# A change to a kernel

A Trainium2 kernel in raw Bass. Each change is traced through the code before it is run; then its result is given, and at the end why.

## The inputs

From the reference program:

~~~python
kernel_name = 'mk_perceiver_d2_seqx_r4_59ca26'
~~~

The reference program's inputs, by name, type and shape:

~~~text
x: float32 [4, 256, 256]
ctx_1024: float32 [4, 4096, 256]
mask_BxSxS2_ik1: int32 [4, 256, 4096]
L0_xattn_Wq: float32 [1024, 256]
L0_xattn_bq: float32 [1024]
L0_xattn_Wk: float32 [1024, 256]
L0_xattn_bk: float32 [1024]
L0_xattn_Wv: float32 [1024, 256]
L0_xattn_bv: float32 [1024]
L0_xattn_Wo: float32 [256, 1024]
L0_xattn_bo: float32 [256]
L0_attn_in_w: float32 [1024, 256]
L0_attn_conv_w: float32 [512, 1, 4]
L0_attn_conv_b: float32 [512]
L0_attn_xproj_w: float32 [48, 512]
L0_attn_dt_w: float32 [512, 16]
L0_attn_dt_b: float32 [512]
L0_attn_A_log: float32 [512, 16]
L0_attn_D: float32 [512]
L0_attn_out_w: float32 [256, 512]
L0_ffn_norm_gamma: float32 [256]
L0_ffn_slot_norm_gamma: float32 [256]
L0_ffn_slot_embeds: float32 [8, 128, 256]
L0_ffn_w1: float32 [8, 256, 1024]
L0_ffn_b1: float32 [8, 1024]
L0_ffn_w2: float32 [8, 1024, 256]
L0_ffn_b2: float32 [8, 256]
L1_xattn_Wq: float32 [256, 256]
L1_xattn_bq: float32 [256]
L1_xattn_Wk: float32 [256, 256]
L1_xattn_bk: float32 [256]
L1_xattn_Wv: float32 [256, 256]
L1_xattn_bv: float32 [256]
L1_xattn_Wo: float32 [256, 256]
L1_xattn_bo: float32 [256]
L1_attn_Wq: float32 [256, 256]
L1_attn_bq: float32 [256]
L1_attn_Wk: float32 [256, 256]
L1_attn_bk: float32 [256]
L1_attn_Wv: float32 [256, 256]
L1_attn_bv: float32 [256]
L1_attn_Wo: float32 [256, 256]
L1_attn_bo: float32 [256]
L1_ffn_w_gate: float32 [768, 256]
L1_ffn_w_up: float32 [768, 256]
L1_ffn_w_down: float32 [256, 768]
~~~

## The kernel

This version passes the check below. Parts that the changes do not touch are left out, as marked.

~~~python
from collections import namedtuple
from contextlib import ExitStack
import concourse.bass as bass
from concourse import mybir
F32 = mybir.dt.float32
F32R = mybir.dt.float32r
BF16 = mybir.dt.bfloat16
I32 = mybir.dt.int32
ALU = mybir.AluOpType
ACT = mybir.ActivationFunctionType
AX = mybir.AxisListType
P = 128
BANK = 512
B = 4
S = 256
D = 256
S2 = 4096
KD = D // P
QT = S // P
# ... lines 20 to 22 left out
XN_DH = 16
XN_HEADS = 4
XN_GROUPS = D // XN_DH // XN_HEADS
# ... lines 26 to 31 left out
class Kernel:
    def __init__(self, nc, ctx, dram, out):
        self.nc, self.ctx, self.dram, self.out = nc, ctx, dram, out
        self.pe, self.act, self.dve, self.pool, self.sp = nc.tensor, nc.scalar, nc.vector, nc.gpsimd, nc.sync
    def sb(self, name, shape, dt=F32, scope=None, side=None):
        return (scope or self.ctx).enter_context(self.nc.sbuf_tensor(name, shape, dt, side=side))
    def sems(self, prefix, names, scope=None):
        names = names.split()
        return namedtuple(prefix, names)(*(self.semaphore(f"{prefix}_{n}", scope) for n in names))
    def sem_row(self, prefix, n, scope=None):
        return [self.semaphore(f"{prefix}{i}", scope) for i in range(n)]
    def semaphore(self, name, scope=None):
        if scope is None:
            return self.ctx.enter_context(self.nc.semaphore(name))
        scope.append(self.nc.alloc_semaphore(name=name))
# ... lines 47 to 49 left out
    k.PS = k.ctx.enter_context(k.nc.psum_tensor("psum", [P, 8, BANK], F32))
    k.ident = k.sb("identity", [P, P])
# ... lines 52 to 56 left out
    k.stats = k.sb("ln_stats", [P, NT, 6])
    k.mv = k.sb("ln_mean_var", [P, NT, 2])
    k.std = k.sb("ln_std", [P, NT])
    k.rstd = k.sb("ln_rstd", [P, NT])
# ... lines 61 to 79 left out
        last = k.dve.bn_aggr(k.mv[:, t, :], k.stats[:, t, :])
# ... lines 81 to 113 left out
        last = k.pe.matmul(out, l, r, start=(n == 0), stop=(n == len(terms) - 1))
# ... lines 115 to 118 left out
def wide_tiles(k, scope):
    def sb(name, shape, dt=F32):
        return k.sb("xw_" + name, shape, dt, scope)
# ... lines 122 to 128 left out
    first = [t["ctxN"][:, c, :, :].rearrange("p j d -> p (j d)").rearrange("p (k s) -> p k s", k=KD)
# ... lines 130 to 140 left out
    t["neg"], t["total"], t["rinv"] = sb("neg_max", [P, NT]), sb("sum", [P, NT]), sb("rsum", [P, NT])
# ... lines 142 to 151 left out
    sp, d = k.sp, k.dram
# ... lines 153 to 201 left out
def wide_pe(k, t, s, ctxT_in, ctxN_in):
    pe, PS, HK = k.pe, k.PS, XW_HK
# ... lines 204 to 218 left out
    def turn(i, c):
        half = c // 2 + 4 * i
# ... lines 221 to 223 left out
        for j in range(JC):
            at = c * BANK + j * P
# ... lines 226 to 265 left out
        for col, left, right in ((c, t["wk"], t["bq"]), (KD + c, t["wq"], t["bk"])):
# ... lines 267 to 271 left out
    for half in range(TOK // BANK):
# ... lines 273 to 309 left out
    act, PS, d = k.act, k.PS, k.dram
# ... lines 311 to 340 left out
    for half in range(TOK // BANK):
# ... lines 342 to 363 left out
def wide_dve(k, t, s, ctxT_in, ctxN_in):
    dve, PS, HK = k.dve, k.PS, XW_HK
# ... lines 366 to 382 left out
        dve.tensor_reduce(t["neg"][:, i:i + 1], t["peaks"][:, i % 2, :], AX.X, ALU.max, negate=True).then_inc(s.neg, 1)
    def reciprocal_sum(i):
        dve.wait_ge(s.exp, XW_PIECES * (i + 1))
        dve.tensor_reduce(t["total"][:, i:i + 1], t["sums"][:, i % 2, :], AX.X, ALU.add).then_inc(s.total, 1)
        dve.wait_ge(s.total, i + 1)
        dve.reciprocal(t["rinv"][:, i:i + 1], t["total"][:, i:i + 1]).then_inc(s.rinv, 1)
# ... lines 389 to 424 left out
        last = dve.tensor_scalar(t["bvB"][:, h, :], k.ones[:], t["bv"][:, h:h + 1], None, ALU.mult)
# ... lines 426 to 437 left out
    for half in range(TOK // BANK):
# ... lines 439 to 491 left out
    def sb(name, shape, dt=F32):
        return k.sb("ctx_" + name, shape, dt, scope)
# ... lines 494 to 507 left out
        self.step, self.at = step, 0
# ... lines 509 to 514 left out
    sp, d = k.sp, k.dram
# ... lines 516 to 550 left out
def context_pe(k, t, sems, banks):
    s, kp, kr, ks = sems
    pe, PS = k.pe, k.PS
# ... lines 554 to 565 left out
    def values(i, pair):
        if i:
            pe.wait_ge(s.vc, 2 * i - 1 + pair)
        for j in range(2):
            at = (2 * pair + j) * P
# ... lines 571 to 619 left out
MX_DI, MX_N, MX_RANK, MX_TAPS = 512, 16, 16, 4
MX_DT, MX_PAD = MX_DI // P, MX_TAPS - 1
MX_HALF = 2 * S
MX_NQ = 2
# ... lines 624 to 644 left out
    def sb(name, shape, dt=F32):
        return k.sb("mx_" + name, shape, dt, scope)
# ... lines 647 to 667 left out
    sp, d = k.sp, k.dram
    sp.dma_start(t["in_w"], d["L0_attn_in_wT"].rearrange("(k p) n -> p k n", p=P)).then_inc(s.in_w, 16)
    sp.wait_ge(s.clear, 3)
    for at in (0, MX_COPY):
# ... lines 672 to 683 left out
        half, m, q = mx_unit(i)
# ... lines 685 to 697 left out
def mixer_pe(k, t, s, ct, cs):
    pe, PS, DT = k.pe, k.PS, MX_DT
# ... lines 700 to 704 left out
        for half in range(2):
# ... lines 706 to 718 left out
    for half in range(2):
# ... lines 720 to 725 left out
        half, m = c // DT, c % DT
# ... lines 727 to 735 left out
    def spread(half, q):
        for j in range(2 * MX_NQ):
            r = 2 * MX_NQ * (half * MX_NU + q) + j
            row = MX_RANK + q * MX_NQ + j // 2 + MX_N * (j % 2)
# ... lines 740 to 787 left out
    act, PS, DT, d = k.act, k.PS, MX_DT, k.dram
# ... lines 789 to 795 left out
        for half in range(2):
# ... lines 797 to 799 left out
        for half in range(2):
# ... lines 801 to 828 left out
        half, m = c // DT, c % DT
# ... lines 830 to 833 left out
        half, m = c // DT, c % DT
# ... lines 835 to 858 left out
        half, m, q = mx_unit(i)
# ... lines 860 to 881 left out
    dve, PS, DT = k.dve, k.PS, MX_DT
# ... lines 883 to 894 left out
    for half in range(2):
# ... lines 896 to 920 left out
        half, m, q = mx_unit(i)
# ... lines 922 to 929 left out
        half, m, q = mx_unit(i)
# ... lines 931 to 951 left out
        half, m, q = mx_unit(i)
# ... lines 953 to 1003 left out
    def sb(name, shape, dt=F32):
        return k.sb("moe_" + name, shape, dt, scope)
# ... lines 1006 to 1021 left out
def moe_sems(k, clear):
    return k.sems("moe", "slots gamma b1 b2 w1 w2 w1h w1l w2h w2l sq root norm sn st_pe st_dve st_act "
                         "lpe lneg lexp frec filled tpe tcopy gpe shi go hpe gelu hhi hlo", clear)
def moe_sp(k, t, s):
    sp, d = k.sp, k.dram
# ... lines 1027 to 1036 left out
    def load_b2(e):
        if e:
            sp.wait_ge(s.go, me_out(e - 1, B - 1) + 1)
# ... lines 1040 to 1062 left out
def moe_pe(k, t, s):
    pe, PS = k.pe, k.PS
# ... lines 1065 to 1076 left out
        for half in range(2):
# ... lines 1078 to 1087 left out
    def fill_turned(e):
        pe.wait_ge(s.filled, B * (e + 1))
# ... lines 1090 to 1149 left out
def moe_act(k, t, s):
    act, PS, d = k.act, k.PS, k.dram
    def logits():
        return PS[:, 0:2, :].rearrange("p a n -> p (a n)")
    def split_w1(e):
# ... lines 1155 to 1157 left out
        act.copy(t["w1"][:, 0, :, :], t["w1_raw"][:]).then_inc(s.w1h, 1)
    def split_w2(e):
        act.wait_ge(s.w2, 16 * (e + 1))
        if e:
            act.wait_ge(s.gpe, me_out(e - 1, B - 1) + 1)
        act.copy(t["w2"][:, 0, :, :], t["w2_raw"][:]).then_inc(s.w2h, 1)
# ... lines 1164 to 1183 left out
    for kind, tiles in enumerate((t["slots"], k.Y)):
        for i in range(NT):
            if kind:
                act.wait_ge(k.ln.y, 2 * NT + i + 1)
            if kind + i:
                act.wait_ge(s.sq, kind * NT + i)
            act.activation(t["square"], tiles[:, i, :], ACT.Square,
                           accum_out=t["norms"][:, kind, i:i + 1]).then_inc(s.sq, 1)
    act.wait_ge(s.sq, 2 * NT)
    act.activation(t["norms"][:], t["norms"][:], ACT.Sqrt).then_inc(s.root, 1)
    for kind, dst in enumerate((t["slotsT"], k.YT)):
        for g in range(NT // 4):
            act.wait_ge(s.st_pe, 4 * kind + KD * g + 2)
            act.copy(dst[:, 1, 4 * g * P:4 * (g + 1) * P], PS[:, 4 * kind + KD * g + 1, :]).then_inc(s.st_act, 1)
# ... lines 1198 to 1215 left out
def moe_dve(k, t, s):
    dve, PS = k.dve, k.PS
    def logits():
        return PS[:, 0:2, :].rearrange("p a n -> p (a n)")
    def fill_weights(e):
# ... lines 1221 to 1224 left out
        dve.reciprocal(t["fill_r"][:, e, :], t["fill_sum"][:, e, :]).then_inc(s.frec, 1)
        dve.wait_ge(s.frec, e + 1)
        for b in range(B):
            f = t["fill"][:, e % 2, b * S:(b + 1) * S]
            dve.tensor_scalar(f, f, t["fill_r"][:, e, b:b + 1], None, ALU.mult).then_inc(s.filled, 1)
# ... lines 1230 to 1234 left out
    def turned(n, dst):
        dve.wait_ge(s.tpe, n + 1)
        dve.tensor_copy(dst, PS[:, 4 + n % 2, :].rearrange("p (j q) -> p j q", j=4)).then_inc(s.tcopy, 1)
# ... lines 1238 to 1252 left out
    def hidden(e):
        if e:
            dve.wait_ge(s.gpe, me_out(e - 1, B - 1) + 1)
# ... lines 1256 to 1262 left out
    def output(e, b):
# ... lines 1264 to 1266 left out
        dve.tensor_tensor(t["EO"][:, e, b, :], PS[:, 6 + use % 2, 0:D], t["b2"][:], ALU.add).then_inc(s.go, 1)
    norm_dve(k, 2)
    dve.wait_ge(s.root, 1)
# ... lines 1270 to 1272 left out
    dve.reciprocal(t["norms"][:], t["norms"][:]).then_inc(s.norm, 1)
    dve.wait_ge(s.norm, 2)
    dve.tensor_scalar(t["norms"][:], t["norms"][:], float(D) ** 0.5, None, ALU.mult).then_inc(s.norm, 1)
    dve.wait_ge(s.norm, 3)
    for kind, (tiles, weight) in enumerate(((t["slots"], t["slot_gamma"]), (k.Y, t["gamma"]))):
        for i in range(NT):
            dve.scalar_tensor_tensor(tiles[:, i, :], tiles[:, i, :], t["norms"][:, kind, i:i + 1], weight, ALU.mult,
                                     ALU.mult).then_inc(s.sn, 1)
    for kind, dst in enumerate((t["slotsT"], k.YT)):
        for g in range(NT // 4):
            dve.wait_ge(s.st_pe, 4 * kind + KD * g + 1)
            dve.tensor_copy(dst[:, 0, 4 * g * P:4 * (g + 1) * P], PS[:, 4 * kind + KD * g, :]).then_inc(s.st_dve, 1)
# ... lines 1285 to 1311 left out
XN_PAIRS = XN_HEADS // 2 * XN_GROUPS
XN_W = 32
XN_KT = S2 // P
XN_STEPS = XN_KT // 2
XN_VW = XN_DH + 1
XN_VPAD = XN_W - XN_VW
XN_HALF = P // 2
XN_SHIFT = 2 * XN_DH
XN_LOW = XN_SHIFT + 2
XN_ROWS = XN_LOW + XN_DH
XN_KEY_ROWS = ((0, 0), (XN_DH, 1), (XN_LOW, 0))
XN_QUERY_ROWS = ((0, 0), (XN_DH, 0), (XN_LOW, 1))
XN_SCALE = XN_DH ** -0.5
XN_N = B * XN_PAIRS
XN_TOP = CH * QT
XN_LEAD = 6
XN_KSLOTS, XN_KHALVES = 4, 2
XN_EXP_BANK, XN_EXP_BANKS, XN_ACC = 4, 3, 7
XN_MIX_NORM, XN_MIX_QUERY, XN_MIX_TILES = 3 * ME_E, 3 * ME_E + 2, 6
XN_MIX_FROM = {6: 0, 7: ME_E + 3}
XN_MIXED, XN_NORM_2 = {8: 6, 19: 7}, 3
XN_USE = {}
def narrow_before(n, step):
# ... lines 1335 to 1356 stand in the diff
        for step in range(XN_STEPS):
            uses += narrow_before(n, step) + [("exp", n, step, a) for a in range(2)]
    XN_USE.update((use, r) for r, use in enumerate(uses + XN_LAST))
narrow_numbers()
def narrow_bank(*use):
    return XN_EXP_BANK + XN_USE[use] % XN_EXP_BANKS
XN_LATE = 24 * S
def narrow_mix_bank(i):
    return 3 if i in (1, 3, 5) else XN_ACC
def narrow_rows(a, first=0, last=XN_ROWS):
    return slice(a * XN_HALF + first, a * XN_HALF + last)
def narrow_load_keys(k, there, tile, n, half):
    b, pair = n // XN_PAIRS, n % XN_PAIRS
    cols = slice(half * S2 // XN_KHALVES, (half + 1) * S2 // XN_KHALVES)
    k.sp.wait_ge(k.ctx_sems[3][2 * pair // XN_PAIRS], 32 * CH * (b + 1))
    for a in range(2):
        head = slice((2 * pair + a) * XN_DH, (2 * pair + a + 1) * XN_DH)
        for at, word in XN_KEY_ROWS:
            k.sp.dma_start(tile[narrow_rows(a, at, at + XN_DH), cols], k.K_words[word, b, head, cols]).then_inc(there, 16)
def narrow_early(k, scope, s):
    k.xn_keys = k.sb("xn_k_words", [P, S2], F32, scope, "right")
    k.xn_keys_in = k.sem_row("xn_keys0_", XN_KHALVES)
    for there in (s.w1h, s.w1l, s.w2h, s.w2l):
        k.sp.wait_ge(there, ME_E)
    for half in range(XN_KHALVES):
        narrow_load_keys(k, k.xn_keys_in[half], k.xn_keys, 0, half)
def narrow_tiles(k, scope):
    def sb(name, shape, dt=F32):
        return k.sb("xn_" + name, shape, dt, scope)
    t = {"wq": sb("wq", [P, KD, D]), "bq": sb("bq", [P, KD]), "wo": sb("wo", [P, KD, D]),
         "bo": sb("bo", [P, D]), "bv": sb("bv", [P, KD]), "bvB": sb("bv_all_columns", [P, KD, P]),
         "row": sb("row_constant", [P, D]), "qx": sb("q_whole", [P, KD, S]), "qw": sb("q_words", [P, 2, KD, S], F32R),
         "Q": sb("q_stack", [P, 2, XN_PAIRS, S], F32R),
# ... lines 1390 to 1410 stand in the diff
    def spread_queries(b):
        for word in range(2):
            if word:
                sp.wait_ge(s.qlo, b + 1)
            else:
                sp.wait_ge(s.taken, XN_USE["query", b] + 1)
            sp.dma_start(Qd[word, b].rearrange("(c p) s -> p c s", p=P), t["qw"][:, word, :, :].bitcast(F32)).then_inc(
                s.q_out, 16)
        sp.wait_ge(s.q_out, 32 * (b + 1))
        if b >= 2:
            sp.wait_ge(s.made, XN_USE["exp", XN_PAIRS * (b - 1) - 1, XN_STEPS - 1, 1] + 1)
        for at, word in XN_QUERY_ROWS:
            for a in range(2):
                sp.dma_start(t["Q"][narrow_rows(a, at, at + XN_DH), b % 2, :, :].bitcast(F32),
                             Qd[word, b].rearrange("(r a i) s -> a i r s", a=2, i=XN_DH)[a]).then_inc(s.q_in, 16)
    def load_values(n):
# ... lines 1427 to 1432 stand in the diff
            sp.dma_start(tile[rows, :].rearrange("p (c n) -> p c n", n=P),
                         k.ones[rows, None, :].to_broadcast([XN_LOW - XN_SHIFT, S2 // P, P])).then_inc(s.k_ones, 16)
    sp.dma_start(t["wq"][:], d["L1_xattn_WqT"].rearrange("(k p) n -> p k n", p=P)).then_inc(s.wq, 16)
    sp.dma_start(t["bq"][:], d["L1_xattn_bq"]).then_inc(s.wq, 16)
    sp.dma_start(t["wo"][:], d["L1_xattn_WoT"].rearrange("(k p) n -> p k n", p=P)).then_inc(s.weights, 16)
    sp.dma_start(t["bv"][:], d["L1_xattn_bv"]).then_inc(s.weights, 16)
    sp.dma_start(t["bo"][:], d["L1_xattn_bo"].rearrange("(a d) -> a d", a=1).partition_broadcast(P)).then_inc(
        s.weights, 16)
    load_values(0)
    spread_queries(0)
    for n in range(1, XN_KSLOTS):
        load_keys(n, 0)
        load_keys(n, 1)
        if n == 1:
            load_values(1)
    sp.wait_ge(s.mixed, NT)
    ffn_weights_sp(k)
    causal_early_sp(k)
    for n in range(XN_N):
        if n + 2 < XN_N:
            sp.wait_ge(s.sum, XN_STEPS * (n + 1))
            load_values(n + 2)
        if n % XN_PAIRS == 2 and n // XN_PAIRS + 1 < B:
            spread_queries(n // XN_PAIRS + 1)
        if n + XN_KSLOTS < XN_N:
# ... lines 1458 to 1463 stand in the diff
    def query(b):
        pool.wait_ge(s.taken, XN_USE["query", b] + 1)
        if b:
            pool.wait_ge(s.q_out, 32 * b)
        pool.tensor_tensor(t["qw"][:, 1, :, :], t["qx"][:], t["qw"][:, 0, :, :].bitcast(F32), ALU.subtract
                           ).then_inc(s.qlo, 1)
    def zeros(b):
        if b >= 2:
            pool.wait_ge(s.made, XN_USE["exp", XN_PAIRS * (b - 1) - 1, XN_STEPS - 1, 1] + 1)
        for a in range(2):
            rows = narrow_rows(a, XN_SHIFT, XN_LOW)
            pool.tensor_copy(t["Q"][rows, b % 2, :, :].rearrange("p r s -> p (r s)"),
                             k.zero[rows, 0:1].to_broadcast([XN_LOW - XN_SHIFT, XN_PAIRS * S])).then_inc(s.zeros, 1)
            pool.wait_ge(s.zeros, 2 * b + a + 1)
    def words(m):
        pool.wait_ge(s.neg, m + 1)
        if m:
            pool.wait_ge(s.made, XN_USE["shift", m - 1] + 1)
        pool.tensor_copy(t["neg_words"][:, :, 0], t["neg"][:, m % 2, :]).then_inc(s.words, 1)
# ... lines 1483 to 1496 stand in the diff
    zeros(1)
    query(0)
    pool.wait_ge(s.weights, 48)
    for c in range(KD):
        last = pool.tensor_scalar(t["bvB"][:, c, :], k.ones[:], t["bv"][:, c:c + 1], None, ALU.mult)
    last.then_inc(s.wide, 1)
    words(0)
    for n in range(XN_N):
# ... lines 1505 to 1516 stand in the diff
        if n + 1 < XN_N:
            words(n + 1)
        if 1 <= n <= NT:
# ... lines 1520 to 1526 stand in the diff
    K, Q = [tile[:].bitcast(F32R) for tile in t["K"]], t["Q"]
    def free(*use):
        if XN_USE[use] >= XN_EXP_BANKS:
            pe.wait_ge(s.taken, XN_USE[use] - XN_EXP_BANKS + 1)
    def mixed(i, e):
        if e == 0 and i >= XN_MIX_TILES:
            pe.wait_ge(s.mixed, 5 if i == 6 else 7)
        elif e == 0 and i >= 2:
            pe.wait_ge(s.mixed, i - 1)
        last = pe.matmul(PS[:, narrow_mix_bank(i), 0:D], k.moe_mixT[:, e, i * P:(i + 1) * P],
                         k.moe_out[:, e, i // QT, :], start=(e == 0), stop=(e == ME_E - 1))
        if e == ME_E - 1:
            last.then_inc(s.mix_pe, 1)
    def mixed_from(first, last):
        for p in range(first, last):
            mixed(p // ME_E, p % ME_E)
    def normed(b):
        free("normed", b)
        pe.wait_ge(s.y, QT * (b + 1))
        for c in range(KD):
            for q in range(QT):
                at = (c * QT + q) * P
                last = pe.transpose(PS[:, narrow_bank("normed", b), at:at + P], k.Y[:, b * QT + q, c * P:(c + 1) * P],
                                    k.ident[:])
        last.then_inc(s.made, 1)
    def query(b):
        free("query", b)
        pe.wait_ge(s.taken, XN_USE["normed", b] + 1)
        for c in range(KD):
            for kd in range(KD):
                last = pe.matmul(PS[:, narrow_bank("query", b), c * S:(c + 1) * S], t["wq"][:, kd, c * P:(c + 1) * P],
                                 k.YT[:, kd, b * S:(b + 1) * S], start=(kd == 0), stop=(kd == KD - 1))
        last.then_inc(s.made, 1)
    def row_constant(_):
        free("row", 0)
        pe.wait_ge(s.wide, 1)
        pe.wait_ge(s.weights, 48)
        for c in range(KD):
            last = pe.matmul(PS[:, narrow_bank("row", 0), 0:D], t["bvB"][:, c, :], t["wo"][:, c, :], start=(c == 0),
                             stop=(c == KD - 1))
        last.then_inc(s.made, 1)
    def shift_rows(m):
        free("shift", m)
        pe.wait_ge(s.words, 2 * (m + 1))
        for a in range(2):
            for q in range(QT):
# ... lines 1573 to 1604 stand in the diff
            pe.wait_ge(s.top_read, x - 1)
        elif x == 1:
            pe.wait_ge(s.mixed, XN_MIX_TILES)
        if i == 0 and m % XN_PAIRS == 0:
            pe.wait_ge(s.zeros, 2 * (m // XN_PAIRS + 1))
            pe.wait_ge(s.k_ones, 16 * 2 * XN_KSLOTS)
            pe.wait_ge(s.q_in, 96 * (m // XN_PAIRS + 1))
        if i % (XN_TOP // XN_KHALVES) == 0:
            pe.wait_ge(keys[m % XN_KSLOTS][i * XN_KHALVES // XN_TOP], 96 * (m // XN_KSLOTS + 1))
    def maxima(x, a):
        m, c, q = x // XN_TOP, x % XN_TOP // QT, x % QT
        return pe.matmul(PS[:, 2 * (x % 2) + a, :], Q[narrow_rows(a), m // XN_PAIRS % 2, m % XN_PAIRS, q * P:(q + 1) * P],
                         K[m % XN_KSLOTS][narrow_rows(a), c * BANK:(c + 1) * BANK], start=True, stop=True)
    def exponentials(n, step, a, half):
        kt = 2 * step + half
        return pe.matmul(PS[:, narrow_bank("exp", n, step, a), half * S:(half + 1) * S],
                         K[n % XN_KSLOTS][narrow_rows(a), kt * P:(kt + 1) * P],
                         Q[narrow_rows(a), n // XN_PAIRS % 2, n % XN_PAIRS, :], start=True, stop=True)
    def slots(n, step):
        x = XN_STEPS * n + step + XN_TOP + XN_LEAD
        more = x < XN_N * XN_TOP
        if step == 0:
            pe.wait_ge(s.taken, XN_USE["shift", n] + 1)
        for a in range(2):
# ... lines 1629 to 1632 left out
            if more:
                maxima(x, 1 - a).then_inc(s.top, 1)
            exponentials(n, step, a, 1).then_inc(s.made, 1)
    def weighted(n, step):
        if step == 0:
            pe.wait_ge(values[n % 2], 16 * (n // 2 + 1))
            if n:
                pe.wait_ge(s.acc, n)
            else:
                pe.wait_ge(s.pads, 1)
                pe.wait_ge(s.mixed, NT)
        pe.wait_ge(s.taken, XN_USE["exp", n, step, 1] + 1)
        for half in range(2):
            for a in range(2):
                at = (2 * (2 * step + half) + a) * XN_VW
                j = 2 * half + a
                last = pe.matmul(PS[W * j:W * (j + 1), XN_ACC, 0:S], t["V"][:, n % 2, at:at + W],
                                 t["weights"][:, step % 4, a, half, :], start=(step == 0), stop=(step == XN_STEPS - 1),
                                 skip_group_check=True)
        last.then_inc(s.sum, 1)
    mixed_from(0, XN_MIX_NORM)
    normed(0)
    mixed_from(XN_MIX_NORM, XN_MIX_QUERY)
    pe.wait_ge(s.wq, 32)
# ... lines 1657 to 1663 stand in the diff
        if x == XN_TOP + XN_LEAD - 2:
            shift_rows(0)
        maxima_ready(x)
        for a in range(2):
            maxima(x, a).then_inc(s.top, 1)
        for i, first in XN_MIX_FROM.items():
            if first <= x < first + ME_E:
                mixed(i, x - first)
    for n in range(XN_N):
        for step in range(XN_STEPS):
            for kind, which in narrow_before(n, step):
                between[kind](which)
            slots(n, step)
            if step >= 2:
# ... lines 1678 to 1680 left out
    for step in (XN_STEPS - 2, XN_STEPS - 1):
        weighted(XN_N - 1, step)
    for kind, which in XN_LAST:
        between[kind](which)
def narrow_act(k, t, sems):
    s, keys, values = sems
    act, PS = k.act, k.PS
    def made(*use):
        act.wait_ge(s.made, XN_USE[use] + 1)
        return PS[:, narrow_bank(*use), :]
    def root(b):
        act.wait_ge(s.aggr, b + 1)
        tiles = slice(b * QT, (b + 1) * QT)
        act.activation(k.std[:, tiles], k.mv[:, tiles, 1], ACT.Sqrt, bias=k.eps[:, 0:1]).then_inc(s.root, 1)
    def normed(b):
        act.copy(k.YT[:, :, b * S:(b + 1) * S], made("normed", b).rearrange("p (c s) -> p c s", c=KD)).then_inc(s.taken, 1)
    def query(b):
        bank = made("query", b)
        if b:
            act.wait_ge(s.qlo, b)
            act.wait_ge(s.q_out, 32 * b)
        for c in range(KD):
            act.activation(t["qw"][:, 0, c, :], bank[:, c * S:(c + 1) * S], ACT.Identity, bias=t["bq"][:, c:c + 1])
        for c in range(KD):
            last = act.activation(t["qx"][:, c, :], bank[:, c * S:(c + 1) * S], ACT.Identity, bias=t["bq"][:, c:c + 1])
        last.then_inc(s.taken, 1)
    def row_constant(_):
        act.copy(t["row"][:], made("row", 0)[:, 0:D]).then_inc(s.taken, 1)
    def shift_rows(m):
        bank = made("shift", m)
        for a in range(2):
# ... lines 1712 to 1731 stand in the diff
        if a == 0 and at >= 4:
            act.wait_ge(s.sum, at - 3)
        act.activation(t["weights"][:, step % 4, a, :, :], bank.rearrange("p (t s) -> p t s", t=2), ACT.Exp,
# ... lines 1735 to 1743 stand in the diff
    query(0)
    root(1)
    normed(1)
    root(2)
    normed(2)
    shift_rows(0)
    root(3)
    for n in range(XN_N):
        for step in range(XN_STEPS):
            for kind, which in narrow_before(n, step):
                between[kind](which)
            for a in range(2):
                exponentials(n, step, a)
            if step == 1 and n:
                accumulated(n - 1)
    accumulated(XN_N - 1)
    for kind, which in XN_LAST:
        between[kind](which)
def narrow_dve(k, t, sems):
    s, keys, values = sems
    dve, PS = k.dve, k.PS
    def maxima(x):
        m, c, q = x // XN_TOP, x % XN_TOP // QT, x % QT
        dve.wait_ge(s.top, 2 * (x + 1))
        dve.tensor_reduce(t["peaks"][:, m % 2, q, :, c], PS[:, 2 * (x % 2):2 * (x % 2) + 2, :], AX.X, ALU.max
                          ).then_inc(s.top_read, 1)
    def shift(m):
        dve.wait_ge(s.top_read, XN_TOP * (m + 1))
        if m >= 2:
# ... lines 1773 to 1783 stand in the diff
        x = k.X[:, b * QT:(b + 1) * QT, :]
        dve.tensor_tensor(x, x, t["proj"], ALU.add).then_inc(s.x, 1)
        dve.wait_ge(s.x, b + 1)
        for i in range(b * QT, (b + 1) * QT):
            dve.bn_stats(k.stats[:, i, :], k.X[:, i, :]).then_inc(k.ln.stats, 1)
    def mixed(i):
        dve.wait_ge(s.mix_pe, i + 1)
        dve.scalar_tensor_tensor(k.X[:, i, :], PS[:, narrow_mix_bank(i), 0:D], k.moe_mix_r[:, i:i + 1],
                                 k.X[:, i, :], ALU.mult, ALU.add).then_inc(s.mixed, 1)
        dve.wait_ge(s.mixed, i + 1)
        dve.bn_stats(k.stats[:, i, :], k.X[:, i, :]).then_inc(s.stats, 1)
    def normed(b):
        tiles = range(b * QT, (b + 1) * QT)
        dve.wait_ge(s.stats, QT * (b + 1))
        for i in tiles:
            last = dve.bn_aggr(k.mv[:, i, :], k.stats[:, i, :])
        last.then_inc(s.aggr, 1)
        dve.wait_ge(s.root, b + 1)
        dve.reciprocal(k.rstd[:, b * QT:(b + 1) * QT], k.std[:, b * QT:(b + 1) * QT]).then_inc(s.rstd, 1)
        dve.wait_ge(s.rstd, b + 1)
# ... lines 1804 to 1810 stand in the diff
    mixed(2)
    mixed(3)
    normed(1)
    mixed(4)
    mixed(5)
    normed(2)
    for x in range(XN_N * XN_TOP):
        maxima(x)
        if x in XN_MIXED:
            mixed(XN_MIXED[x])
            if XN_MIXED[x] == NT - 1:
                normed(B - 1)
# ... lines 1823 to 1837 stand in the diff
    place_ffn_weights(k)
    with ExitStack() as scope:
        t, sems = narrow_tiles(k, scope), narrow_sems(k)
        for engine in (narrow_sp, narrow_pool, narrow_pe, narrow_act, narrow_dve):
            engine(k, t, sems)
    k.nc.all_engine_barrier()
FFN_BLOCKS = FFN_I * D // P // FFN_BLOCK
FFN_W_MAX = 7.0
FFN_W_NAMES = ("w_up", "w_gate", "w_down")
FFN_W_SIZE = FFN_I * D // P
def place_ffn_weights(k):
    room, late = k.moe_out[:].rearrange("p e b d -> p (e b d)"), k.moe_mixT[:].rearrange("p e s -> p (e s)")
    parts = [room[:, i * FFN_W_SIZE:(i + 1) * FFN_W_SIZE] for i in range(5)]
    k.ffn_flat = parts[0:3]
    k.ffn_weights = [part.rearrange("p (k n) -> p k n", n=n) for part, n in zip(parts, (D, D, FFN_I))]
    k.ffn_upT, k.ffn_gateT = (part.rearrange("p (k n) -> p k n", k=KD) for part in parts[3:5])
    k.ffn_downT = late[:, XN_LATE:XN_LATE + FFN_W_SIZE].rearrange("p (k n) -> p k n", n=D)
    steps = room[:, 5 * FFN_W_SIZE:5 * FFN_W_SIZE + 6 * FFN_BLOCKS].rearrange("p (a n b) -> p a n b", a=2, n=3)
    k.ffn_steps = steps[:, 0], steps[:, 1]
    k.fw = k.sems("mlw", "peak step inverse units raised ready")
# ... lines 1858 to 1862 left out
def ffn_weight_dve(k, n):
    dve, flat, step, inverse = k.dve, k.ffn_flat[n], k.ffn_steps[0][:, n, :], k.ffn_steps[1][:, n, :]
# ... lines 1865 to 1867 left out
    dve.tensor_reduce(step, blocks, AX.X, ALU.max, apply_absolute_value=True).then_inc(k.fw.peak, 1)
    dve.wait_ge(k.fw.peak, n + 1)
    dve.tensor_scalar(step, step, 1.0 / FFN_W_MAX, FFN_SCALE_MIN, ALU.mult, ALU.max).then_inc(k.fw.step, 1)
    dve.wait_ge(k.fw.step, n + 1)
    dve.reciprocal(inverse, step).then_inc(k.fw.inverse, 1)
    dve.wait_ge(k.fw.inverse, n + 1)
    dve.tensor_tensor(blocks, blocks, inverse[:, :, None].to_broadcast(spread), ALU.mult).then_inc(k.fw.units, 1)
    dve.wait_ge(k.fw.units, n + 1)
    dve.tensor_scalar(flat, flat, FFN_ROUND, None, ALU.add).then_inc(k.fw.raised, 1)
    dve.wait_ge(k.fw.raised, n + 1)
    dve.scalar_tensor_tensor(blocks, blocks, FFN_ROUND, step[:, :, None].to_broadcast(spread), ALU.subtract,
                             ALU.mult).then_inc(k.fw.ready, 1)
# ... lines 1880 to 1897 left out
    def sb(name, shape, dt=F32):
        return k.sb("ca_" + name, shape, dt, scope)
# ... lines 1900 to 1904 left out
    t["neg"], t["total"], t["rsum"] = sb("neg_max", [P, NT]), sb("sum", [P, NT]), sb("rsum", [P, NT])
    t["O"], t["OT"] = sb("o", [P, NT, D]), sb("o_transposed", [P, KD, TOK])
    return t
def causal_sems(k):
    return k.sems("ca", "biases cleared mask bq qkv_pe qk v score_pe masked neg exp rsum at_pe at o_pe o ot_pe ot_dve "
                        "ot_act plus x_pe x")
def causal_sp(k, t, s):
    sp, d = k.sp, k.dram
# ... lines 1913 to 1920 left out
def causal_pe(k, t, s):
    pe, PS = k.pe, k.PS
# ... lines 1923 to 1925 left out
    for half in range(TOK // BANK):
# ... lines 1927 to 1946 left out
    for i in range(NT):
        keys, at = ca_keys(i), (i - i % QT) * P
# ... lines 1949 to 1959 left out
    for i in range(NT):
        tiles = i % QT + 1
        pe.wait_ge(s.at, i + 1)
# ... lines 1963 to 1982 left out
def causal_act(k, t, s):
    act, PS = k.act, k.PS
# ... lines 1985 to 1989 left out
    for half in range(TOK // BANK):
# ... lines 1991 to 1996 left out
    for i in range(NT):
        keys = ca_keys(i)
        act.wait_ge(s.neg, i + 1)
        act.activation(t["A"][:, i, 0:keys], t["A"][:, i, 0:keys], ACT.Exp, bias=t["neg"][:, i:i + 1],
                       accum_out=t["total"][:, i:i + 1]).then_inc(s.exp, 1)
    act.wait_ge(s.rsum, 1)
    for i in range(NT):
        act.wait_ge(s.o_pe, i + 1)
        act.mul(t["O"][:, i, :], PS[:, ca_bank(CA_O + i), 0:D], t["rsum"][:, i:i + 1]).then_inc(s.o, 1)
    for g in range(NT // 4):
        act.wait_ge(s.ot_pe, KD * g + 2)
        act.copy(t["OT"][:, 1, 4 * g * P:4 * (g + 1) * P], PS[:, KD * g + 1, :]).then_inc(s.ot_act, 1)
def causal_dve(k, t, s):
    dve, PS = k.dve, k.PS
# ... lines 2011 to 2013 left out
    dve.tensor_scalar(t["bq"][:], t["bq"][:], CA_SCALE, None, ALU.mult).then_inc(s.bq, 1)
    dve.wait_ge(s.biases, 32)
    for i in range(NT):
        dve.wait_ge(s.qkv_pe, CA_V + i + 1)
        dve.tensor_tensor(t["V"][:, i, :], PS[:, ca_bank(CA_V + i), 0:D], t["bv"][:], ALU.add).then_inc(s.v, 1)
    dve.wait_ge(s.mask, 1)
    for i in range(NT):
        keys = ca_keys(i)
        dve.wait_ge(s.score_pe, i + 1)
        dve.tensor_tensor(t["A"][:, i, 0:keys], PS[:, ca_bank(CA_S + i), 0:keys], t["causal"][:, 2 * P - keys:],
                          ALU.add).then_inc(s.masked, 1)
        dve.wait_ge(s.masked, i + 1)
        dve.tensor_reduce(t["neg"][:, i:i + 1], t["A"][:, i, 0:keys], AX.X, ALU.max, negate=True).then_inc(s.neg, 1)
    dve.wait_ge(s.exp, NT)
    dve.reciprocal(t["rsum"][:], t["total"][:]).then_inc(s.rsum, 1)
    for i in range(NT):
        keys = ca_keys(i)
        dve.wait_ge(s.at_pe, i + 1)
        dve.tensor_copy(t["AT"][:, i, 0:keys], PS[:, ca_bank(CA_AT + i), 0:keys]).then_inc(s.at, 1)
    for g in range(NT // 4):
        dve.wait_ge(s.ot_pe, KD * g + 1)
        dve.tensor_copy(t["OT"][:, 0, 4 * g * P:4 * (g + 1) * P], PS[:, KD * g, :]).then_inc(s.ot_dve, 1)
    dve.wait_ge(k.ln.y, 4 * NT)
    for i in range(NT):
        dve.tensor_tensor(k.X[:, i, :], k.X[:, i, :], t["bo"][:], ALU.add).then_inc(s.plus, 1)
        dve.wait_ge(s.x_pe, i + 1)
        dve.wait_ge(s.plus, i + 1)
        dve.tensor_tensor(k.X[:, i, :], k.X[:, i, :], PS[:, 4 + i % 4, 0:D], ALU.add).then_inc(s.x, 1)
        dve.wait_ge(s.x, i + 1)
        dve.bn_stats(k.stats[:, i, :], k.X[:, i, :]).then_inc(k.ln.stats, 1)
# ... lines 2044 to 2061 left out
    def sb(name, shape, dt=F32):
        return k.sb("ml_" + name, shape, dt, scope)
    return {"upT": k.ffn_upT, "gateT": k.ffn_gateT, "downT": k.ffn_downT,
            "round": sb("round_col", [P, 1]), "peak": sb("peak", [P, 5, ML_IT]), "one": sb("one_peak", [1, 5]),
            "pair": sb("scale_pair", [1, 5, 2]), "unit": sb("unit", [1, 3, 2]), "scales": sb("scales", [P, 5, 2]),
            "up": sb("up", [P, ML_IT, TOK]), "gate": sb("gate", [P, ML_IT, TOK]), "sig": sb("sigmoid", [P, ML_IT, TOK])}
def mlp_sems(k):
    return k.sems("ml", "round turn_pe copied peak_y peak_gate peak_up peak_act peak_out top top_pe one unit step inverse pair "
                        "both_pe scale r q sg sr sq gated product out x")
def mlp_pe(k, t, s):
    pe, PS = k.pe, k.PS
    def turned(call, w, rows, cols):
        for c in range(cols):
            for r0 in range(0, rows, 3):
                if call >= 6:
                    pe.wait_ge(s.copied, call - 5)
                for j in range(min(3, rows - r0)):
                    last = pe.transpose(PS[:, ml_bank(call), j * P:(j + 1) * P], w[:, r0 + j, c * P:(c + 1) * P], k.ident[:])
                last.then_inc(s.turn_pe, 1)
                call += 1
    def scale_of(n):
        pe.wait_ge(s.top, n + 1)
        if n:
            pe.wait_ge(s.one, n)
        pe.transpose(PS[0:1, 6, 0:P], t["peak"][:, n, 0:1], k.ident[:]).then_inc(s.top_pe, 1)
        pe.wait_ge(s.pair, n + 1)
        if n:
            pe.wait_ge(s.scale, n)
        pe.matmul(PS[:, 7, 0:2], k.ones[0:1, :], t["pair"][0:1, n, :], start=True, stop=True).then_inc(s.both_pe, 1)
    def projected(call, wT):
# ... lines 2092 to 2122 left out
def mlp_act(k, t, s):
    act, PS = k.act, k.PS
    def turned(call, width, n, dst):
        per_row = (dst.shape[2] - 1) // width + 1
        for i in range(n):
            act.wait_ge(s.turn_pe, call + i + 1)
            act.copy(dst[:, i // per_row, i % per_row * width:(i % per_row + 1) * width],
                     PS[:, ml_bank(call + i), 0:width]).then_inc(s.copied, 1)
# ... lines 2131 to 2133 left out
    def projected(call, out):
        for half in range(TOK // BANK):
# ... lines 2136 to 2165 left out
def mlp_dve(k, t, s):
    dve, PS = k.dve, k.PS
    peak, pair, unit = t["peak"], t["pair"], t["unit"]
    def largest(n, m, v, there):
        dve.tensor_reduce(peak[:, n, m:m + 1], v, AX.X, ALU.max, apply_absolute_value=True).then_inc(there, 1)
    def scale_of(n, parts, there, of=None):
        dve.wait_ge(there, parts)
        dve.tensor_reduce(peak[:, n, 0:1], peak[:, n, 0:parts], AX.X, ALU.max).then_inc(s.top, 1)
# ... lines 2174 to 2176 left out
        dve.tensor_scalar(pair[:, n, 0:1], t["one"][:, n:n + 1], 1.0 / ML_A_MAX if of is None else of[:, 1:2],
                          FFN_SCALE_MIN, ALU.mult, ALU.max).then_inc(s.step, 1)
        dve.wait_ge(s.step, n + 1)
        if of is None:
            dve.reciprocal(pair[:, n, 1:2], pair[:, n, 0:1]).then_inc(s.pair, 1)
        else:
            dve.reciprocal(unit[:, 2, n - 3:n - 2], pair[:, n, 0:1]).then_inc(s.inverse, 1)
            dve.wait_ge(s.inverse, n - 2)
            dve.tensor_tensor(pair[:, n, 1:2], unit[:, 2, n - 3:n - 2], of[:, 0:1], ALU.mult).then_inc(s.pair, 1)
        dve.wait_ge(s.both_pe, n + 1)
        dve.tensor_copy(t["scales"][:, n, :], PS[:, 7, 0:2]).then_inc(s.scale, 1)
    def unit_of(i, scale, times=None):
        if times is None:
            dve.tensor_copy(unit[:, i, 0:1], pair[:, scale, 0:1]).then_inc(s.unit, 1)
# ... lines 2191 to 2259 left out
def program(nc, dram, out):
    with ExitStack() as ctx:
# ... lines 2262 to 2264 left out
        first = []
# ... lines 2266 to 2306 left out
~~~

## The check

Each version is built for the chip and then run in the instruction-level simulator with its race detector on. The run must end, and the outputs must be finite and agree with the reference within bounds. A version can fail by a data race, a semaphore race, a deadlock, NaN or inf, wrong values, a read of memory that it has not written, or a refusal by the build. The simulator fills memory that was never written with NaN and refuses most reads of bytes that still belong to an earlier tile.

## Change 1, to the kernel above

~~~diff
--- before.py
+++ after.py
@@ -1335,22 +1335,17 @@
     uses = []
     if step == 2 and n == 0:
         uses.append(("normed", B - 1))
-    if step == 3 and n:
-        uses.append(("turned", n - 1))
     if step == 4 and n % XN_PAIRS == 2 and n // XN_PAIRS + 1 < B:
         uses.append(("query", n // XN_PAIRS + 1))
     if step == 6 and n == 0:
         uses.append(("row", 0))
-    if n and n % XN_PAIRS == 0:
-        if step == 10:
-            uses.append(("out", n // XN_PAIRS - 1))
-        if step == 12:
-            uses.append(("projected", n // XN_PAIRS - 1))
+    if n and n % XN_PAIRS == 0 and step == 15:
+        uses.append(("projected", n // XN_PAIRS - 1))
     if step == 14 and n + 1 < XN_N:
         uses.append(("shift", n + 1))
     return uses
 XN_FIRST = [("normed", 0), ("query", 0), ("normed", 1), ("normed", 2), ("shift", 0)]
-XN_LAST = [("turned", XN_N - 1), ("out", B - 1), ("projected", B - 1)]
+XN_LAST = [("projected", B - 1)]
 def narrow_numbers():
     uses = list(XN_FIRST)
     for n in range(XN_N):
@@ -1390,21 +1385,21 @@
          "K": [k.xn_keys] + [sb(f"k_words{i}", [P, S2]) for i in range(1, XN_KSLOTS)], "V": sb("v", [P, 2, XN_KT * 2 * XN_VW + XN_VPAD]),
          "peaks": sb("peaks", [P, 2, QT, 2, CH]),
          "neg": sb("neg_max", [P, 2, QT * 2]), "neg_words": sb("neg_words", [P, QT * 2, 2], F32R),
-         "sel": sb("sum_of_halves", [P, XN_HALF]), "sums": sb("sums", [P, S]), "turned": sb("turned", [P, QT, 2, XN_W]), "rsum": sb("rsum", [P, QT, 2]),
-         }
+         "sums": sb("sums", [P, 2, S]), "denominators": sb("denominators", [P, KD, 2, S])}
     late = k.moe_mixT[:].rearrange("p e s -> p (e s)")
     t["weights"] = late[:, 0:16 * S].rearrange("p (i a t s) -> p i a t s", i=4, a=2, t=2)
-    t["O"] = late[:, 16 * S:20 * S].rearrange("p (i q d) -> p i q d", i=2, q=QT)
+    t["O"] = late[:, 16 * S:20 * S].rearrange("p (c i s) -> p c i s", c=KD, i=2)
     t["OT"] = late[:, 20 * S:22 * S].rearrange("p (c s) -> p c s", c=KD)
     t["proj"] = late[:, 22 * S:24 * S].rearrange("p (q d) -> p q d", q=QT)
     return t
 def narrow_sems(k):
-    s = k.sems("xn", "mix_pe mixed stats aggr root rstd y wq k_ones weights pads zeros made taken qlo q_out q_in top top_read neg words sum acc rsum sel o wide row plus x")
+    s = k.sems("xn", "mix_pe mixed stats aggr root rstd y wq k_ones weights pads zeros made taken qlo q_out q_in top top_read neg words sum acc o_in den_out den_in halves den o wide row plus x")
     return s, [k.xn_keys_in] + [k.sem_row(f"xn_keys{slot}_", XN_KHALVES) for slot in range(1, XN_KSLOTS)], k.sem_row("xn_values", 2)
 def narrow_sp(k, t, sems):
     s, keys, values = sems
     sp, d = k.sp, k.dram
     vs = k.ctx_sems[0].vs
+    Dd = k.nc.dram_tensor("denominator_rows", (B, D // XN_DH, 2, S), F32, kind="Internal").ap()
     Qd = k.nc.dram_tensor("q_rows", (2, B, D, S), F32, kind="Internal").ap()
     def load_keys(n, half):
         narrow_load_keys(k, keys[n % XN_KSLOTS][half], t["K"][n % XN_KSLOTS], n, half)
@@ -1427,6 +1422,28 @@
         sp.wait_ge(vs, 16 * CH * (n // XN_PAIRS + 1))
         sp.dma_start(t["V"][:, n % 2, 0:XN_KT * 2 * XN_VW].rearrange("p (c n) -> p c n", c=CH), k.V_all[n // XN_PAIRS, :, :, n % XN_PAIRS, :].rearrange(
             "c p n -> p c n")).then_inc(values[n % 2], 16)
+    def head_rows(n):
+        b, pair = n // XN_PAIRS, n % XN_PAIRS
+        sp.wait_ge(s.acc, n + 1)
+        if n:
+            sp.wait_ge(s.o_in, 64 * n)
+            sp.wait_ge(s.den_out, 64 * n)
+        if b and pair == 0:
+            sp.wait_ge(s.o, b)
+        for a in range(2):
+            head = 2 * pair + a
+            c, first = head * XN_DH // P, head * XN_DH % P
+            for half in range(2):
+                at = XN_W * (2 * half + a)
+                sp.dma_start(t["O"][first:first + XN_DH, c, half, :], t["sums"][at:at + XN_DH, n % 2, :]
+                             ).then_inc(s.o_in, 16)
+                sp.dma_start(Dd[b, head, half:half + 1, :], t["sums"][at + XN_DH:at + XN_VW, n % 2, :]).then_inc(s.den_out, 16)
+    def spread_denominators(b):
+        sp.wait_ge(s.den_out, 64 * XN_PAIRS * (b + 1))
+        for c in range(KD):
+            heads = Dd[b, c * P // XN_DH:(c + 1) * P // XN_DH].rearrange("h i s -> h (i s)")
+            sp.dma_start(t["denominators"][:, c, :, :].rearrange("p i s -> p (i s)"),
+                         heads[:, None, :].to_broadcast([P // XN_DH, XN_DH, 2 * S])).then_inc(s.den_in, 16)
     for tile in t["K"]:
         for a in range(2):
             rows = narrow_rows(a, XN_SHIFT, XN_LOW)
@@ -1458,6 +1475,9 @@
             sp.wait_ge(s.made, XN_USE["exp", n, XN_STEPS - 1, 1] + 1)
             load_keys(n + XN_KSLOTS, 0)
             load_keys(n + XN_KSLOTS, 1)
+        head_rows(n)
+        if n % XN_PAIRS == XN_PAIRS - 1:
+            spread_denominators(n // XN_PAIRS)
 def narrow_pool(k, t, sems):
     s = sems[0]
     pool = k.pool
@@ -1483,14 +1503,11 @@
         pool.wait_ge(s.words, 2 * m + 1)
         pool.tensor_tensor(t["neg_words"][:, :, 1], t["neg"][:, m % 2, :], t["neg_words"][:, :, 0].bitcast(F32),
                            ALU.subtract).then_inc(s.words, 1)
-    def normalised(n):
-        b, pair = n // XN_PAIRS, n % XN_PAIRS
-        pool.wait_ge(s.rsum, n + 1)
-        if b >= 2 and pair == 0:
-            pool.wait_ge(s.made, XN_USE["out", b - 2] + 1)
-        pool.tensor_tensor(t["O"][:, b % 2, :, 2 * pair * XN_DH:2 * (pair + 1) * XN_DH].rearrange(
-            "p q (h n) -> p q h n", h=2), t["turned"][:, :, :, 0:XN_DH],
-            t["rsum"][:, :, :, None].to_broadcast([P, QT, 2, XN_DH]), ALU.mult).then_inc(s.o, 1)
+    def halves(b):
+        pool.wait_ge(s.o_in, 64 * XN_PAIRS * (b + 1))
+        if b:
+            pool.wait_ge(s.made, XN_USE["projected", b - 1] + 1)
+        pool.tensor_tensor(t["OT"], t["O"][:, :, 0, :], t["O"][:, :, 1, :], ALU.add).then_inc(s.halves, 1)
     pool.memset(t["V"][:, :, XN_KT * 2 * XN_VW:], 0.0).then_inc(s.pads, 1)
     pool.wait_ge(s.pads, 1)
     zeros(0)
@@ -1505,12 +1522,11 @@
         if n % XN_PAIRS == 2 and n // XN_PAIRS + 1 < B:
             query(n // XN_PAIRS + 1)
         if n % XN_PAIRS == 1 and 0 < n // XN_PAIRS < B - 1:
-            pool.wait_ge(s.o, n - 1)
             pool.wait_ge(s.words, 2 * (n + 1))
             pool.wait_ge(s.plus, min(n - 1, NT))
             zeros(n // XN_PAIRS + 1)
-        if n:
-            normalised(n - 1)
+        if n and n % XN_PAIRS == 0:
+            halves(n // XN_PAIRS - 1)
         if n == 0:
             pool.wait_ge(s.taken, XN_USE["row", 0] + 1)
             pool.tensor_tensor(t["row"][:], t["row"][:], t["bo"][:], ALU.add).then_inc(s.row, 1)
@@ -1520,7 +1536,7 @@
             pool.wait_ge(s.row, 1)
             pool.wait_ge(s.y, n)
             pool.tensor_tensor(k.X[:, n - 1, :], k.X[:, n - 1, :], t["row"][:], ALU.add).then_inc(s.plus, 1)
-    normalised(XN_N - 1)
+    halves(B - 1)
 def narrow_pe(k, t, sems):
     s, keys, values = sems
     pe, PS, W = k.pe, k.PS, XN_W
@@ -1573,32 +1589,15 @@
                 last = pe.matmul(PS[narrow_rows(a, XN_SHIFT, XN_LOW), narrow_bank("shift", m), q * P:(q + 1) * P],
                                  t["neg_words"][:, q * 2 + a, :].bitcast(F32), k.ident[:], start=True, stop=True)
         last.then_inc(s.made, 1)
-    def turned(n):
-        free("turned", n)
-        pe.wait_ge(s.acc, n + 1)
-        for q in range(QT):
-            last = pe.matmul(PS[:, narrow_bank("turned", n), q * XN_HALF:(q + 1) * XN_HALF],
-                             t["sums"][:, q * P:(q + 1) * P], t["sel"][:], start=True, stop=True)
-        last.then_inc(s.made, 1)
-    def transposed_out(b):
-        free("out", b)
-        pe.wait_ge(s.o, XN_PAIRS * (b + 1))
-        for c in range(KD):
-            for q in range(QT):
-                col = (c * QT + q) * P
-                last = pe.transpose(PS[:, narrow_bank("out", b), col:col + P], t["O"][:, b % 2, q, c * P:(c + 1) * P],
-                                    k.ident[:])
-        last.then_inc(s.made, 1)
     def projected(b):
         free("projected", b)
-        pe.wait_ge(s.taken, XN_USE["out", b] + 1)
+        pe.wait_ge(s.o, b + 1)
         for q in range(QT):
             for c in range(KD):
                 last = pe.matmul(PS[:, narrow_bank("projected", b), q * D:(q + 1) * D], t["OT"][:, c, q * P:(q + 1) * P],
                                  t["wo"][:, c, :], start=(c == 0), stop=(c == KD - 1))
         last.then_inc(s.made, 1)
-    between = {"normed": normed, "query": query, "row": row_constant, "shift": shift_rows, "turned": turned, "out": transposed_out,
-               "projected": projected}
+    between = {"normed": normed, "query": query, "row": row_constant, "shift": shift_rows, "projected": projected}
     def maxima_ready(x):
         m, i = x // XN_TOP, x % XN_TOP
         if x >= 2:
@@ -1657,7 +1656,6 @@
     query(0)
     mixed_from(XN_MIX_QUERY, XN_MIX_TILES * ME_E)
     normed(1)
-    pe.wait_ge(s.sel, 1)
     for x in range(XN_TOP + XN_LEAD):
         if x == XN_NORM_2:
             normed(2)
@@ -1712,20 +1710,12 @@
             rows = narrow_rows(a, XN_SHIFT, XN_LOW)
             last = act.copy(t["Q"][rows, m // XN_PAIRS % 2, m % XN_PAIRS, :], bank[rows, 0:S])
         last.then_inc(s.taken, 1)
-    def turned(n):
-        bank = made("turned", n)
-        if n:
-            act.wait_ge(s.o, n)
-        act.copy(t["turned"][:].rearrange("p q h n -> p (q h n)"), bank[:, 0:QT * XN_HALF]).then_inc(s.taken, 1)
-    def transposed_out(b):
-        act.copy(t["OT"].rearrange("p c s -> p (c s)"), made("out", b)).then_inc(s.taken, 1)
     def projected(b):
         bank = made("projected", b)
         if b:
             act.wait_ge(s.x, b)
         act.copy(t["proj"].rearrange("p q d -> p (q d)"), bank).then_inc(s.taken, 1)
-    between = {"normed": normed, "query": query, "row": row_constant, "shift": shift_rows, "turned": turned, "out": transposed_out,
-               "projected": projected}
+    between = {"normed": normed, "query": query, "row": row_constant, "shift": shift_rows, "projected": projected}
     def exponentials(n, step, a):
         at = XN_STEPS * n + step
         bank = made("exp", n, step, a)
@@ -1735,9 +1725,10 @@
                        scale=XN_SCALE).then_inc(s.taken, 1)
     def accumulated(n):
         act.wait_ge(s.sum, XN_STEPS * (n + 1))
-        if n:
-            act.wait_ge(s.made, XN_USE["turned", n - 1] + 1)
-        act.copy(t["sums"][:], PS[:, XN_ACC, 0:S]).then_inc(s.acc, 1)
+        if n >= 2:
+            act.wait_ge(s.o_in, 64 * (n - 1))
+            act.wait_ge(s.den_out, 64 * (n - 1))
+        act.copy(t["sums"][:, n % 2, :], PS[:, XN_ACC, 0:S]).then_inc(s.acc, 1)
     root(0)
     normed(0)
     act.wait_ge(s.wq, 32)
@@ -1773,11 +1764,15 @@
             dve.wait_ge(s.words, 2 * (m - 1))
         dve.tensor_reduce(t["neg"][:, m % 2, :], t["peaks"][:, m % 2, :, :, :].rearrange("p q a c -> p (q a) c"), AX.X,
                           ALU.max, negate=True).then_inc(s.neg, 1)
-    def reciprocal_sum(n):
-        dve.wait_ge(s.taken, XN_USE["turned", n] + 1)
-        if n:
-            dve.wait_ge(s.o, n)
-        dve.reciprocal(t["rsum"][:], t["turned"][:, :, :, XN_DH]).then_inc(s.rsum, 1)
+    def normalised(b):
+        den = t["denominators"]
+        dve.wait_ge(s.den_in, 32 * (b + 1))
+        dve.tensor_tensor(den[:, :, 0, :], den[:, :, 0, :], den[:, :, 1, :], ALU.add).then_inc(s.den, 1)
+        dve.wait_ge(s.den, 2 * b + 1)
+        dve.reciprocal(den[:, :, 0, :], den[:, :, 0, :]).then_inc(s.den, 1)
+        dve.wait_ge(s.den, 2 * b + 2)
+        dve.wait_ge(s.halves, b + 1)
+        dve.tensor_tensor(t["OT"], t["OT"], den[:, :, 0, :], ALU.mult).then_inc(s.o, 1)
     def projected(b):
         dve.wait_ge(s.taken, XN_USE["projected", b] + 1)
         dve.wait_ge(s.plus, QT * (b + 1))
@@ -1804,7 +1799,6 @@
         for i in tiles:
             dve.tensor_scalar(k.Y[:, i, :], k.X[:, i, :], k.mv[:, i, 0:1], k.rstd[:, i:i + 1], ALU.subtract,
                               ALU.mult).then_inc(s.y, 1)
-    dve.tensor_tensor(t["sel"][:], k.ident[:, 0:XN_HALF], k.ident[:, XN_HALF:], ALU.add).then_inc(s.sel, 1)
     mixed(0)
     mixed(1)
     normed(0)
@@ -1823,15 +1817,14 @@
         if x % XN_TOP == XN_TOP - 1:
             shift(x // XN_TOP)
         n, step = (x - XN_TOP - XN_LEAD) // XN_STEPS, (x - XN_TOP - XN_LEAD) % XN_STEPS
-        if n > 0 and step == 6:
-            reciprocal_sum(n - 1)
+        if n > 0 and n % XN_PAIRS == 0 and step == 11:
+            normalised(n // XN_PAIRS - 1)
         if n > 0 and n % XN_PAIRS == 0 and step == 15:
             projected(n // XN_PAIRS - 1)
     ffn_weight_dve(k, 0)
     ffn_weight_dve(k, 1)
-    reciprocal_sum(XN_N - 2)
     ffn_weight_dve(k, 2)
-    reciprocal_sum(XN_N - 1)
+    normalised(B - 1)
     projected(B - 1)
 def cross_attention_narrow(k, rest):
     causal_early(k, rest)
~~~

### Trace

1. The diff, hunk by hunk.
- `narrow_before`, `XN_LAST`: "turned" and "out" leave the bank rotation. "projected" moves to step 15.
- `narrow_tiles`: `sel`, `turned`, `rsum` go. `sums` becomes [P, 2, S], `denominators` [P, KD, 2, S] is new, and `O` is viewed as (c i s) over the same 4·S columns.
- `narrow_sems`: `rsum`, `sel` go; `o_in den_out den_in halves den` arrive.
- `narrow_sp`: DRAM `Dd`, `head_rows`, `spread_denominators`, and their calls at the end of each loop trip.
- `narrow_pool`: `normalised` becomes `halves`; one wait on `s.o` goes.
- `narrow_pe`: `turned`, `transposed_out` and the `sel` wait go. `projected` waits on `s.o`.
- `narrow_act`: two copies go. `accumulated` writes a `sums` slot.
- `narrow_dve`: `reciprocal_sum` becomes `normalised(b)`, the `sel` add goes, and the call points move.

2. Constants: XN_GROUPS = 256/16/4 = 4, XN_PAIRS = 8, XN_N = 32, XN_STEPS = 16, and XN_TOP = 8·2 = 16 for the eight 512-column key chunks. Do PE and ACT agree on use numbers? Both walk `narrow_before(n, step)` and then the two exp uses, as `narrow_numbers` does. Shift sits at step 14 and projected at step 15, each alone. `free("projected", b)` waits for the use three earlier in the same rotation. Both `between` tables hold exactly the kinds still produced. The numbering agrees.

3. Layout of the result. `weighted` writes PSUM rows 32·j with j = 2·half + a, from V columns starting at (2·(2·step + half) + a)·17. `head_rows` reads rows at = `XN_W * (2 * half + a)`: 16 value rows, then row at+16 for the denominator, `at + XN_VW` being its end. Both use the same index. For n = 0, a = 1: head 1, c = 0, first = 16. For pair 7, a = 1: head 15, c = 1, first = 112, ending at 128. Feature c·128 + p is what `t["wo"][:, c, :]` contracts, and the old O columns `2 * pair * XN_DH` had the same head order. The old `sel` summed the two 64-row halves; `halves` and the first add of `normalised` now do that. The algebra matches.

4. Denominator broadcast. `Dd[b, c*8:(c+1)*8]` becomes [8, 512], is broadcast to [8, 16, 512], and lands in 128 partitions × 512. Partition h·16 + i gets head c·8 + h, matching step 3. The destination is 2-D with 128 rows and the source 3-D with 8·16; the counts agree at 65,536 elements. Does the builder demand equal shapes? No printed line settles it, so this is left as a small risk. A source may repeat, as the Trainium skill's DMA page states. Partitions are stepped by dim 0 of the SBUF side, as that page requires.

5. Reuse of `sums`. ACT `accumulated(n)` writes slot n % 2. For n = 2 it waits `o_in` ≥ 64 and `den_out` ≥ 64. Each `head_rows` adds 2·2·16 = 64 to each semaphore, so both waits mean `head_rows(0)` has landed. For n = 31 the threshold is 1920, covering trips 0 to 29, the last of which read slot 1. Can a later trip's partial increments meet the threshold? `head_rows(n)` waits `64 * n` on both before issuing, so only one trip is in flight. The full-count rule for shared DMA semaphores is kept.

6. Reuse of `O`. `head_rows(8)` waits `s.o` ≥ 1. That comes from the last op of DVE `normalised(0)`, after its `s.halves` ≥ 1, so Pool has read all of O. Heads 0 to 15 are written in trips 0 to 7, and Pool's `halves(0)` waits 64·8 = 512. The first write of O needs PE's MoE mixing to be finished with this part of `moe_mixT`: `weighted(0, 0)` waits `s.mixed` ≥ NT, and `acc` follows `sum`. This closes.

7. Reuse of `denominators` and `Dd`. `spread_denominators(1)` comes at trip 15, after trip 8 waited `s.o` ≥ 1, so `normalised(0)` has finished reading. The DRAM read waits `den_out` ≥ 512·(b+1), all 32 row writes of that batch. Each batch owns its part of `Dd`. DVE waits `den_in` 32·(b+1): two DMAs of 16 each, the next pair held back by `s.o`. Inside DVE, `den` reaches 2b+1 and 2b+2, each waited before its dependent read.

8. `OT`. Pool `halves(b)` for b ≥ 1 waits made "projected" b−1, so PE has stopped reading. DVE multiplies in place after `s.halves`, and PE waits `s.o` ≥ b+1. The Pool and DVE operands are all SBUF. DVE operands span from partition 0, so no pair starts in different quadrants.

9. Deadlock, first boundary. SP trip 7: `head_rows(7)` waits `acc` ≥ 8, given by ACT after exponentials (8, 1). That needs weighted (7, 15), issued by PE in slot (8, 1). SP then spreads the denominators. Pool's `halves(0)` at n = 8 needs `o_in` 512 and nothing from later steps. DVE reaches `normalised(0)` after maxima x = 8·16 + 11 + 22 = 161, issued by PE in slot (8, 11). PE meets `projected(0)` before slot (8, 15), so it waits only on work already reachable. ACT copies `proj`, and DVE's `projected(0)` follows maxima of slot (8, 15), which PE issues after its own projected. No cycle.

10. Does Pool's block in `halves(0)` starve `words(9)`? PE needs `words(9)` for the shift at (8, 14); `halves(0)` clears soon after (8, 1). Does SP's wait in `head_rows(8)` starve loads? Trip 8 has already loaded values 10 and keys 12, and `s.o` = 1 comes at about (8, 11). `accumulated(10)` at (11, 1) needs `head_rows(8)`, which has passed. At trip 2, `spread_queries(1)` waits the query use of (2, 4), reachable without `head_rows(2)`.

11. Batch ends. DVE's last x is 511, giving n = 30, step 9, so n = 8, 16, 24 all meet steps 11 and 15. The tail runs `normalised(3)` and `projected(3)`. SP trip 31 waits `acc` 32 from the last `accumulated`, then spreads batch 3; Pool's tail `halves(3)` waits 2048 = 64·32. PE's XN_LAST waits `s.o` ≥ 4. `ffn_weight_dve` before them waits on nothing from this chain in its printed lines. This drains.

12. Removed waits. Pool's `s.o` wait before `zeros` guarded no bytes that zeros touches, and the `s.words` wait that stays, on a later Pool instruction, covers the same earlier Pool work; zeros writes `Q` and waits `made` for the exp use of pair 7 or 15. The `sel` wait goes with all readers of `sel`. ACT's wait on "turned" is replaced by step 5.

13. Space. Growth is 1024 for `sums` plus 4096 for `denominators`, minus 256 + 512 + 16: about 4.3 KB per partition. The total depends on left-out tiles, causal ones included, so it cannot be formed. It remains a risk, as do three more semaphores.

14. Weighing. The riskiest new access is the DMA write into `O` for the next batch, closed by `sp.wait_ge(s.o, b)`; next is the overwrite of `sums`, closed by the `o_in` and `den_out` waits in `accumulated`. No race, cycle or wrong index was found. What remains is a build refusal through space or the DMA shape mismatch. The forecast is a pass.

Verdict before the run: it passes the check (chance of passing: 82 in 100).

### Result

The version passed the check. It also gave the right result on a Trainium2 chip.

## Why change 1 passed

A near version failed with a semaphore race:

~~~text
SemaphoreRace: Activation (I-19293) waits for semaphore $145 xn_o_in >= 64, which can be met by SP (I-10258) (incremented it to 16), SP (I-10260) (incremented it to 32), SP (I-10262) (incremented it to 48), SP (I-10264) (incremented it to 64) and also by SP (I-10285) (incremented it to 80), SP (I-10287) (incremented it to 96), SP (I-10289) (incremented it to 112), SP (I-10291) (incremented it to 128): on hardware the wait may pass after either.
~~~

From that version to this one:

~~~diff
--- before.py
+++ after.py
@@ -1426,4 +1426,7 @@
         b, pair = n // XN_PAIRS, n % XN_PAIRS
         sp.wait_ge(s.acc, n + 1)
+        if n:
+            sp.wait_ge(s.o_in, 64 * n)
+            sp.wait_ge(s.den_out, 64 * n)
         if b and pair == 0:
             sp.wait_ge(s.o, b)
~~~

The weakest place is the pair of completion semaphores `o_in` and `den_out`, each shared by every trip of `head_rows`. One trip issues four DMAs on each, so each rises by 64 per pair. ACT's `accumulated(n)` waits `64 * (n - 1)` on both before it overwrites `sums[:, n % 2, :]`.

The lines that keep this sound are `sp.wait_ge(s.o_in, 64 * n)` and `sp.wait_ge(s.den_out, 64 * n)` under `if n:` in `head_rows`. They stop SP from issuing trip n's DMAs until all of the earlier trips' have landed, so a value of 64·(n−1) can only mean that trips 0 to n−2 are complete.

The near version lacks exactly those lines. Its message shows Activation waiting for `xn_o_in >= 64`, which is the wait of n = 2, met by four SP increments (16 to 64) and also by four later ones (80 to 128), which are likely the DMAs of `head_rows(1)`. The rule comes from the message and from the Trainium skill's DMA page: DMAs in flight together on one semaphore can fill each other's count, so the wait may pass before the earlier data has landed. On a chip, ACT could then overwrite slot 0 of `sums` while a DMA still reads it; that is not run.

The trace in hindsight. Step 5 decided it: it asked whether a later trip's increments could meet the threshold and closed that with the `64 * n` waits, the very lines the near version lacks. Its counts recompute: 4·16 = 64 per trip, and 64·30 = 1920 at n = 31.

Step 12 says that zeros waits for "the exp use of pair 7 or 15". `zeros(b)` uses `XN_PAIRS * (b - 1) - 1`, and b = 2 and 3 give 7 and 15, so the numbers hold;

Step 6 rests partly on the unseen layout of MoE mixing, and step 11 on left-out lines of `ffn_weight_dve`. The pass settles step 4's doubt about the broadcast DMA's shapes and step 13's about space and the semaphore count.

To carry over. When a change has several rounds of DMAs increment one semaphore and another engine waits on an intermediate multiple, check that the issuer waits for the full count of the earlier rounds, or for something that follows the other engine's wait, before it issues the next.
